# A change to a kernel

A Trainium2 kernel in raw Bass. Each change is traced through the code before it is run; then its result is given, and at the end why.

## The inputs

From the reference program:

~~~python
kernel_name = 'mk_gnn_preln_d1_gnn_r64_9ec9bb'
~~~

The reference program's inputs, by name, type and shape:

~~~text
x: float32 [10000, 512]
src: int32 [5000]
dst: int32 [5000]
L0_gnn_Wp0: float32 [512, 512]
L0_gnn_bp0: float32 [512]
L0_gnn_Wl0: float32 [512, 512]
L0_gnn_bl0: float32 [512]
L0_gnn_Wr0: float32 [512, 512]
L0_gnn_g0: float32 [512]
L0_gnn_be0: float32 [512]
L0_gnn_Wp1: float32 [512, 512]
L0_gnn_bp1: float32 [512]
L0_gnn_Wl1: float32 [512, 512]
L0_gnn_bl1: float32 [512]
L0_gnn_Wr1: float32 [512, 512]
L0_gnn_g1: float32 [512]
L0_gnn_be1: float32 [512]
L0_gnn_Wp2: float32 [512, 512]
L0_gnn_bp2: float32 [512]
L0_gnn_Wl2: float32 [512, 512]
L0_gnn_bl2: float32 [512]
L0_gnn_Wr2: float32 [512, 512]
~~~

## The kernel

This version passes the check below. Parts that the changes do not touch are left out, as marked.

~~~python
from contextlib import ExitStack
import concourse.bass as bass
from concourse import mybir
P = 128
ALU = mybir.AluOpType
ACT = mybir.ActivationFunctionType
F32 = mybir.dt.float32
F32R = mybir.dt.float32r
BF16 = mybir.dt.bfloat16
# ... lines 10 to 19 stand in the diff
def sweep(eng, count, ring, low, high, body):
    first, end = 1 - low // ring, (count - high) // ring
    def written_out(i):
        body(i // ring, i % ring, lambda d: 0 <= i + d < count)
    for i in range(-high, first * ring):
        written_out(i)
    with eng.Fori(first, end) as j:
        for s in range(ring):
            body(j, s, lambda d: True)
    for i in range(end * ring, count - low):
        written_out(i)
def sage_kernel(nc, x_in, src_in, dst_in, weights, out):
    N, D = x_in.shape
    E = src_in.shape[0]
    K = D // P
    NODE_TILES = -(-N // P)
    LAST_ROWS = N - (NODE_TILES - 1) * P
    EDGE_TILES = -(-E // P)
    EDGES = EDGE_TILES * P
    EDGE_ROWS = E // EDGE_TILES
# ... lines 40 to 45 stand in the diff
            return ctx.enter_context(nc.sbuf_tensor(name, shape, dt))
        def sem(name):
            return ctx.enter_context(nc.semaphore(name))
        def sems(name, n):
            return [sem(f"{name}{i}") for i in range(n)]
        node_x = nc.dram_tensor("node_x", [NODE_TILES * P, D], F32).ap()
        edge_table = nc.dram_tensor("edge_table", [EDGES + 1, D], F32).ap()
        bank = [ctx.enter_context(nc.psum_tensor(f"bank{i}", [P, 512], F32)) for i in range(8)]
        stage = {m: sb(f"stage_{m}", [P, K, D], F32) for m in "plr"}
        w_high = {m: sb(f"w_high_{m}", [P, K, D], F32R) for m in "plr"}
        w_low = {m: sb(f"w_low_{m}", [P, K, D], F32R) for m in "plr"}
        bias_stage = {m: sb(f"bias_stage_{m}", [P, D], F32) for m in "pl"}
        bias = {m: sb(f"bias_{m}", [P, D], F32) for m in "pl"}
# ... lines 59 to 63 left out
        below = sb("below", [P, P], F32)
# ... lines 65 to 71 stand in the diff
        digit_b = sb("digit_b", [P, P], BF16)
        ident_b = sb("ident_b", [P, P], BF16)
        dst_i = sb("dst_i", [P, EDGE_TILES], I32)
        src_i = sb("src_i", [P, EDGE_TILES], I32)
        hi_i = sb("hi_i", [P, EDGE_TILES], I32)
        lo_i = sb("lo_i", [P, EDGE_TILES], I32)
# ... lines 78 to 84 stand in the diff
        start = sb("start", [P, P], F32)
# ... lines 86 to 89 left out
        rank_in_tile = sb("rank_in_tile", [P, EDGE_TILES], F32)
        rank_i = sb("rank_i", [P, EDGE_TILES], I32)
        rank_hi = sb("rank_hi", [P, EDGE_TILES], F32)
        rank_lo = sb("rank_lo", [P, EDGE_TILES], F32)
        edge_count = sb("edge_count", [P, EDGE_TILES], F32)
        sorted_dst_i = sb("sorted_dst_i", [P, EDGE_TILES], I32)
        sorted_dst = sb("sorted_dst", [P, EDGE_TILES], F32)
        sorted_hi = sb("sorted_hi", [P, EDGE_TILES], F32)
        sorted_lo = sb("sorted_lo", [P, EDGE_TILES], F32)
        sorted_src = sb("sorted_src", [P, EDGE_TILES], I32)
        sorted_share = sb("sorted_share", [P, EDGE_TILES], F32)
        dst_row = sb("dst_row", [P, 1 + EDGES], F32)
        hot = dst_row[:, 1:1 + EDGES].bitcast(BF16).rearrange("p (a t c) -> p a t c", a=2, c=P)
# ... lines 103 to 108 left out
        same = sb("same", [P, EDGE_RING, P], F32R)
        carries = sb("carries", [P, EDGE_RING, P], F32)
        h_pre = sb("h_pre", [P, D], F32)
        h_high = sb("h_high", [P, D], F32R)
        h_low = sb("h_low", [P, D], F32R)
        agg = sb("agg", [P, EDGE_RING, K, P], F32)
        agg_high = sb("agg_high", [P, K, P], F32R)
        agg_low = sb("agg_low", [P, K, P], F32R)
# ... lines 117 to 122 stand in the diff
                words = ring * width // (2 if dt == BF16 else 1)
                view = flat[:, at:at + words].bitcast(dt)
                views.append(view.rearrange("p (s c) -> p s c", s=ring))
                at += words
# ... lines 127 to 148 stand in the diff
        in_rstd = sb("in_rstd", [P, NODE_RING], F32)
# ... lines 150 to 155 left out
        w_loaded = {m: sem(f"w_loaded_{m}") for m in "plr"}
        bias_loaded = {m: sem(f"bias_loaded_{m}") for m in "pl"}
        affine_loaded = sem("affine_loaded")
        w_high_done = {m: sem(f"w_high_done_{m}") for m in "plr"}
        w_low_done = {m: sem(f"w_low_done_{m}") for m in "plr"}
        shift_done = sem("shift_done")
        bias_product = {m: sem(f"bias_product_{m}") for m in "pl"}
        bias_done = {m: sem(f"bias_done_{m}") for m in "pl"}
# ... lines 164 to 169 stand in the diff
        hot_done = sem("hot_done")
        counted = sem("counted")
        prep = sem("prep")
        prep_pe = sem("prep_pe")
        lookup_counts = sem("lookup_counts")
        diag_done = sem("diag_done")
        row_done = sem("row_done")
        hot_t_done = sem("hot_t_done")
        in_tile_done = sem("in_tile_done")
        table_copied = sem("table_copied")
        table_added = sem("table_added")
# ... lines 181 to 189 stand in the diff
        srow_done = sem("srow_done")
        srow_copied = sem("srow_copied")
        owner_ready = sem("owner_ready")
        e_idx = sem("e_idx")
        e_gathered = sems("e_gathered", EDGE_RING)
# ... lines 195 to 203 left out
        e_agg = sem("e_agg")
# ... lines 205 to 233 left out
        def reach(eng, s, value):
            if not isinstance(value, int) or value > 0:
                eng.wait_ge(s, value)
        class Phase:
            def __init__(self, l, count, ring):
                self.l, self.count, self.ring = l, count, ring
            def at(self, j, s, d):
                return j * self.ring + (s + d), (s + d) % self.ring, j + (s + d) // self.ring
            def tiles(self, t):
                return t + (self.l * self.count + 1)
# ... lines 244 to 249 stand in the diff
            return Phase(l, NODE_TILES, NODE_RING)
        def all_edge_rows_stored(eng, l):
            for s in range(EDGE_RING):
                eng.wait_ge(e_stored[s], DMA * (l + 1) * (-(-(EDGE_TILES - s) // EDGE_RING)))
# ... lines 254 to 258 left out
        def _(sp):
# ... lines 260 to 291 left out
            for l in range(LAYERS):
# ... lines 293 to 311 left out
                def move_nodes(j, s, alive):
# ... lines 313 to 318 left out
                    if alive(-2):
                        t, slot, turn = ph.at(j, s, -2)
                        last = isinstance(t, int) and t == NODE_TILES - 1 and l == LAYERS - 1
# ... lines 322 to 325 left out
                    if l == LAYERS - 1 and alive(3):
                        t, slot, turn = ph.at(j, s, 3)
                        rows = P if not isinstance(t, int) or t < NODE_TILES - 1 else LAST_ROWS
                        if not isinstance(t, int) or t >= NODE_RING:
                            sp.wait_ge(n_out, ph.tiles(t - NODE_RING))
                        sp.dma_start(residual[0:rows, slot, :], x_in[bass.ds(t * P, rows), :]
# ... lines 332 to 337 stand in the diff
        def _(pool):
            def triangle(buf, compare, sign=1):
                nc.gpsimd.affine_select(out=buf[:], in_=ones[:], compare_op=compare, fill=0.0, base=0,
                                        pattern=[[sign, P]], channel_multiplier=-sign).then_inc(consts, 1)
            nc.gpsimd.memset(dst_i[:], PAD_NODE).then_inc(pads_done, 1)
            nc.gpsimd.memset(src_i[:], 0).then_inc(pads_done, 1)
            nc.gpsimd.memset(ones[:], 1.0).then_inc(memset_done, 1)
            pool.wait_ge(memset_done, 1)
            triangle(ident, ALU.is_equal)
            triangle(below, ALU.is_gt, -1)
            triangle(above, ALU.is_gt)
            triangle(upto, ALU.is_ge)
            nc.gpsimd.iota(column_no[:], pattern=[[1, P]], base=0, channel_multiplier=0,
# ... lines 351 to 373 stand in the diff
                        return j + (s + d) // ring, (s + d) % ring, j * ring + (s + d)
# ... lines 375 to 424 left out
        def _(pe):
            def split_product(psum, a_high, a_low, m):
                for k in range(K):
                    nc.tensor.matmul(psum, a_low[:, k, :], w_high[m][:, k, :], start=(k == 0), stop=False)
                    nc.tensor.matmul(psum, a_high[:, k, :], w_low[m][:, k, :], start=False, stop=False)
                    last = nc.tensor.matmul(psum, a_high[:, k, :], w_high[m][:, k, :],
                                            start=False, stop=(k == K - 1))
                return last
            def shift_product(m, of, l):
# ... lines 434 to 437 left out
                for k in range(K):
                    last = nc.tensor.matmul(bank[6 if m == "p" else 7][:], shift_cols[:, k, :],
# ... lines 440 to 459 stand in the diff
            nc.tensor.matmul(bank[3][:, 0:P], count_lh[:], above[:], start=True, stop=True
                             ).then_inc(prep_pe, 1)
            pe.wait_ge(prep, 6)
# ... lines 463 to 465 left out
            nc.tensor.matmul(bank[5][:, 0:P], ident[:], start[:], start=True, stop=False,
# ... lines 467 to 519 stand in the diff
                    pe.wait_ge(n_summed, NODE_TILES * l)
                    shift_product("p", "p", l)
# ... lines 522 to 528 stand in the diff
                            pe.wait_ge(in_s_done, t + 1)
                        else:
                            pe.wait_ge(e_gathered[slot], ph.slot(slot, turn))
                        reach(pe, e_xt_low, ph.tiles(t - EDGE_BANKS))
                        for k in range(K):
                            last = nc.tensor.transpose(bank[slot % EDGE_BANKS][:, k * P:(k + 1) * P],
                                                       gathered[:, slot, k * P:(k + 1) * P], ident[:])
                        last.then_inc(e_turned, 1)
                    if alive(-2):
                        t, slot, turn = ph.at(j, s, -2)
                        pe.wait_ge(e_agg_low, ph.tiles(t))
                        reach(pe, e_scaled, ph.tiles(t - EDGE_BANKS))
                        split_product(bank[6 + slot % EDGE_BANKS][:], agg_high, agg_low, "l").then_inc(e_product, 1)
                    if alive(-1):
# ... lines 543 to 554 stand in the diff
                        t, slot, turn = ph.at(j, s, 0)
                        pe.wait_ge(e_xt_low, ph.tiles(t))
# ... lines 557 to 563 stand in the diff
                    if alive(2):
# ... lines 565 to 569 left out
                        reach(pe, n_xt_low, ph.tiles(t - NODE_RING))
                        for k in range(K):
                            last = nc.tensor.transpose(bank[slot][:, k * P:(k + 1) * P],
# ... lines 573 to 582 left out
        def _(act):
            act.wait_ge(consts, CONSTS)
            def high_of(m, l, k):
                act.wait_ge(w_loaded[m], DMA * (l + 1))
                if l and m != "l":
                    act.wait_ge(affine_loaded, 2 * DMA * l)
                    scale = gain[:, k:k + 1]
                else:
                    scale = 1.0
                nc.scalar.activation(w_high[m][:, k, :], stage[m][:, k, :], ACT.Identity, scale=scale
                                     ).then_inc(w_high_done[m], 1)
            for m in "plr":
                for k in range(K):
                    high_of(m, 0, k)
            for m in "pl":
                act.wait_ge(bias_loaded[m], DMA)
                nc.scalar.activation(bias[m][:], bias_stage[m][:], ACT.Identity).then_inc(bias_done[m], 1)
# ... lines 600 to 639 stand in the diff
                                     bias=eps[:]).then_inc(in_s_std, 1)
            def in_centre(t, base, slot, buf):
                act.wait_ge(in_s_off, t + (base + 1))
                nc.scalar.activation(buf[:, slot, :], buf[:, slot, :], ACT.Identity,
                                     bias=in_off[:, slot:slot + 1]).then_inc(in_s_done, 1)
            for l in range(LAYERS):
# ... lines 646 to 649 left out
                def edge_step(j, s, alive):
# ... lines 651 to 662 left out
                    if alive(-2):
# ... lines 664 to 666 left out
                        nc.scalar.activation(edge_out[:, slot, :], bank[6 + slot % EDGE_BANKS][:], ACT.Identity,
                                             scale=sorted_share[:, bass.ds(t, 1)]).then_inc(e_scaled, 1)
                    if alive(-1):
                        t, slot, turn = ph.at(j, s, -1)
                        act.wait_ge(e_agg, ph.tiles(t))
                        reach(act, e_product, ph.tiles(t - 1))
                        nc.scalar.activation(agg_high[:], agg[:, slot], ACT.Identity).then_inc(e_agg_high, 1)
                    if alive(0):
                        t, slot, turn = ph.at(j, s, 0)
# ... lines 676 to 684 stand in the diff
                def node_step(j, s, alive):
                    if alive(2):
                        t, slot, turn = ph.at(j, s, 2)
                        act.wait_ge(n_turned, ph.tiles(t))
                        reach(act, n_product, ph.tiles(t - NODE_RING))
# ... lines 690 to 717 left out
        def _(dve):
# ... lines 719 to 728 left out
            def shifted_bias(m, l):
                dve.wait_ge(bias_loaded[m], DMA * (l + 1))
                dve.wait_ge(bias_product[m], l)
                V.tensor_tensor(bias[m][:], bank[6 if m == "p" else 7][:], bias_stage[m][:], ALU.add
                                ).then_inc(bias_done[m], 1)
            dve.wait_ge(graph_loaded, 2 * DMA)
            V.tensor_scalar(hi_i[:], dst_i[:], 7, None, ALU.arith_shift_right).then_inc(digits, 1)
            V.tensor_scalar(lo_i[:], dst_i[:], 127, None, ALU.bitwise_and).then_inc(digits, 1)
            V.tensor_copy(dst_f[:], dst_i[:]).then_inc(digits, 1)
            dve.wait_ge(digits, 4)
# ... lines 739 to 752 stand in the diff
            dve.wait_ge(prep, 2)
            V.tensor_reduce(tile_start[:], bank[2][:, 0:P], mybir.AxisListType.X, ALU.add).then_inc(prep, 1)
            V.tensor_reduce(column_total[:], count_hl[:], mybir.AxisListType.X, ALU.add).then_inc(prep, 1)
            dve.wait_ge(prep, 4)
            V.tensor_scalar(start[:], bank[3][:, 0:P], tile_start[:], None, ALU.add).then_inc(prep, 1)
            V.tensor_scalar(total_cols[:], ones[:], column_total[:], None, ALU.mult).then_inc(prep, 1)
            for s in range(RANK_RING):
                V.tensor_scalar(lookup[:, s, P:2 * P], count_hl[:], -float(HALF), None, ALU.add).then_inc(lookup_counts, 1)
            dve.wait_ge(prep_pe, 3)
            V.tensor_scalar(has_edges[:], count_lh[:], 0.0, None, ALU.is_gt).then_inc(prep, 1)
            V.tensor_scalar(owner_f[:], bank[4][:, 0:P], -1.0 - BIAS_ROW, None, ALU.add).then_inc(prep, 1)
            dve.wait_ge(prep, 8)
# ... lines 765 to 798 stand in the diff
            dve.wait_ge(rank_digits, 4)
# ... lines 800 to 821 stand in the diff
            V.tensor_copy(sorted_dst[:], field[1]).then_inc(sorted_copied, 1)
            V.reciprocal(sorted_share[:], field[2]).then_inc(sorted_copied, 1)
            dve.wait_ge(sorted_copied, 3)
            V.tensor_scalar(hi_i[:], sorted_dst_i[:], 7, None, ALU.arith_shift_right).then_inc(sorted_copied, 1)
            V.tensor_scalar(lo_i[:], sorted_dst_i[:], 127, None, ALU.bitwise_and).then_inc(sorted_copied, 1)
            dve.wait_ge(sorted_copied, 5)
# ... lines 828 to 846 stand in the diff
                V.bn_aggr(out_mean[:, slot, :], in_s[:, slot, :]).then_inc(done, 1)
# ... lines 848 to 862 left out
            for l in range(LAYERS):
                if l:
# ... lines 865 to 870 stand in the diff
                        in_scale(t, 0, slot)
# ... lines 872 to 877 stand in the diff
                                        ALU.is_equal).then_inc(e_masks, 1)
# ... lines 879 to 885 left out
                    if alive(1):
# ... lines 887 to 890 left out
                        xt_low_of(l, slot, slot % EDGE_BANKS).then_inc(e_xt_low, 1)
# ... lines 892 to 896 left out
                    if alive(-1):
# ... lines 898 to 904 stand in the diff
                            dve.wait_ge(e_masks, ph.tiles(t))
                            for k in range(K):
# ... lines 907 to 913 stand in the diff
                                        ).then_inc(e_agg_low, 1)
                    if alive(0):
                        t, slot, turn = ph.at(j, s, 0)
                        dve.wait_ge(e_projected, ph.tiles(t))
                        reach(dve, e_h_low, ph.tiles(t - 1))
                        if l == 0:
                            dve.wait_ge(in_s_rstd, t + 1)
                            last = V.scalar_tensor_tensor(
                                out=h_pre[:], in0=bank[2 + slot % EDGE_BANKS][:], scalar=in_rstd[:, slot:slot + 1],
                                in1=bias["p"][:], op0=ALU.mult, op1=ALU.add)
                        else:
                            last = V.tensor_tensor(h_pre[:], bank[2 + slot % EDGE_BANKS][:], bias["p"][:], ALU.add)
# ... lines 926 to 1025 left out
        return nc.dram_tensor(name, a.shape, mybir.dt.from_np(a.dtype), kind="ExternalInput").ap()
# ... lines 1027 to 1045 left out
~~~

## The check

Each version is built for the chip and then run in the instruction-level simulator with its race detector on. The run must end, and the outputs must be finite and agree with the reference within bounds. A version can fail by a data race, a semaphore race, a deadlock, NaN or inf, wrong values, a read of memory that it has not written, or a refusal by the build. The simulator fills memory that was never written with NaN and refuses most reads of bytes that still belong to an earlier tile. The race detector takes semaphore waits and drains, with what follows from them, as order. Queue order serves between TensorE's matmuls and transposes, except in the row-tile case below; on another engine it does not order a compute instruction's write after an earlier compute instruction's read, whatever the distance. It also counts as data races, when nothing orders them, two engines on one PSUM bank and 32-partition quadrant, reads included; two matmuls from different row tiles of one tiling mode into one bank and quadrant; and two Pool instructions in which different Q7 cores both read or both write the same 16 partitions, the cores being counted from each operand's start partition. A wait on an engine's compute instruction covers its earlier compute instructions. Most reads of SBUF or PSUM bytes last written under another tensor's name are refused, padding included.

## Change 1, to the kernel above

~~~diff
--- before.py
+++ after.py
@@ -10,10 +10,12 @@
 I32 = mybir.dt.int32
 EPS = 1e-5
 LAYERS = 3
-CONSTS = 14
+CONSTS = 12
 DMA = 16
 RANK_RING = 4
 RANK_BANKS = 2
+CHUNK = 4
+CHUNKS = 2
 EDGE_RING = 4
 EDGE_BANKS = 2
 NODE_RING = 4
@@ -40,6 +42,9 @@
     PAD_NODE = NODE_TILES * P
     BIAS_ROW = EDGES
     HALF = EDGES // 2
+    STEP = CHUNK * CHUNKS
+    STEPS = EDGE_TILES // STEP
+    assert EDGE_TILES % STEP == 0
     assert D == 512 and EDGE_ROWS * EDGE_TILES == E and EDGE_ROWS <= P and NODE_TILES < P and HALF < 4096
     with ExitStack() as ctx:
         def sb(name, shape, dt):
@@ -65,7 +70,6 @@
         above = sb("above", [P, P], F32)
         upto = sb("upto", [P, P], F32)
         column_no = sb("column_no", [P, P], F32)
-        column_no_b = sb("column_no_b", [P, P], BF16)
         partition_no = sb("partition_no", [P, 1], F32)
         eps = sb("eps", [P, 1], F32)
         ones_b = sb("ones_b", [P, P], BF16)
@@ -78,7 +82,7 @@
         dst_f = sb("dst_f", [P, EDGE_TILES], F32)
         hi_f = sb("hi_f", [P, EDGE_TILES], F32)
         lo_f = sb("lo_f", [P, EDGE_TILES], F32)
-        src_f = sb("src_f", [P, EDGE_TILES], F32)
+        edge_values = sb("edge_values", [P, EDGE_TILES, 3], F32)
         count_lh = sb("count_lh", [P, P], F32)
         count_hl = sb("count_hl", [P, P], F32)
         minus_half = sb("minus_half", [P, 1], F32)
@@ -117,6 +121,11 @@
         edge_out = sb("edge_out", [P, EDGE_RING, D], F32)
         xt_high = sb("xt_high", [P, NODE_RING, K, P], F32R)
         xt_low = sb("xt_low", [P, NODE_RING, K, P], F32R)
+        x_tile = sb("x_tile", [P, NODE_RING, D], F32)
+        residual = sb("residual", [P, NODE_RING, D], F32)
+        owner_idx = sb("owner_idx", [P, NODE_RING], I32)
+        edge_row = sb("edge_row", [P, NODE_RING, D], F32)
+        y = sb("y", [P, NODE_RING, D], F32)
         def carve(buf, shapes):
             flat, at, views = buf[:].rearrange(buf_axes[len(buf[:].shape)]), 0, []
             for ring, width, dt in shapes:
@@ -127,22 +136,17 @@
             assert at <= EDGE_RING * D
             return views
         buf_axes = {3: "p a b -> p (a b)", 4: "p a b c -> p (a b c)"}
-        diag_hi, diag_lo, unused = carve(edge_out, [
-            (RANK_RING, P, BF16),
-            (RANK_RING, P, BF16),
+        diag_hi, diag_lo, unused = carve(y, [
+            (STEP, P, BF16),
+            (STEP, P, BF16),
             (3 * RANK_RING, P, BF16)])
         hot_t, lookup = carve(xt_high, [
             (RANK_RING, P, F32R),
             (RANK_RING, 2 * P, F32R)])
-        place, place_tile, placed = carve(agg, [
-            (RANK_RING, P, F32),
-            (RANK_RING, EDGE_TILES, F32),
-            (RANK_RING, 3 * EDGE_TILES, F32)])
-        x_tile = sb("x_tile", [P, NODE_RING, D], F32)
-        residual = sb("residual", [P, NODE_RING, D], F32)
-        owner_idx = sb("owner_idx", [P, NODE_RING], I32)
-        edge_row = sb("edge_row", [P, NODE_RING, D], F32)
-        y = sb("y", [P, NODE_RING, D], F32)
+        place, = carve(agg, [(STEP, P, F32)])
+        place_tile, placed = carve(edge_out, [
+            (STEP, EDGE_TILES, F32),
+            (STEP, 3 * EDGE_TILES, F32)])
         in_stats = sb("in_stats", [P, NODE_RING, 6], F32)
         in_mean = sb("in_mean", [P, NODE_RING, 2], F32)
         in_std = sb("in_std", [P, NODE_RING], F32)
@@ -164,6 +168,7 @@
         bias_stored = sem("bias_stored")
         consts = sem("consts")
         memset_done = sem("memset_done")
+        rows_cleared = sem("rows_cleared")
         pads_done = sem("pads_done")
         graph_loaded = sem("graph_loaded")
         digits = sem("digits")
@@ -181,9 +186,9 @@
         looked_up = sem("looked_up")
         rank_read = sem("rank_read")
         rank_digits = sem("rank_digits")
-        place_done = sem("place_done")
+        place_tile_done = sem("place_tile_done")
         placed_done = sem("placed_done")
-        sorted_tile = sem("sorted_tile")
+        sorted_chunk = sem("sorted_chunk")
         sorted_copied = sem("sorted_copied")
         sorted_ready = sem("sorted_ready")
         sdiag_done = sem("sdiag_done")
@@ -244,6 +249,10 @@
             def slot(self, slot, turn):
                 per_layer = -(-(self.count - slot) // self.ring)
                 return turn * DMA + (self.l * per_layer + 1) * DMA
+        def over_tiles(row, count=CHUNK):
+            return row.rearrange("p (t c) -> p t c", t=1).to_broadcast([P, count, row.shape[1]])
+        def over_columns(values, columns=P):
+            return values.rearrange("p (t c) -> p t c", c=1).to_broadcast([P, values.shape[1], columns])
         def edges(l):
             return Phase(l, EDGE_TILES, EDGE_RING)
         def nodes(l):
@@ -332,6 +341,8 @@
                                      ).then_inc(n_residual[slot], DMA)
                 if l:
                     all_nodes_stored(sp, l - 1)
+                else:
+                    sp.wait_ge(rows_cleared, 2)
                 sweep(sp, NODE_TILES, NODE_RING, -2, 5, move_nodes)
             all_nodes_stored(sp, LAYERS - 1)
         @block.gpsimd
@@ -351,23 +362,41 @@
                            allow_small_or_imprecise_dtypes=True).then_inc(consts, 1)
             nc.gpsimd.iota(partition_no[:], pattern=[[1, 1]], base=0, channel_multiplier=1,
                            allow_small_or_imprecise_dtypes=True).then_inc(consts, 1)
-            pool.wait_ge(consts, 5)
-            nc.gpsimd.tensor_copy(column_no_b[:], column_no[:]).then_inc(consts, 1)
             nc.gpsimd.memset(eps[:], EPS).then_inc(consts, 1)
             nc.gpsimd.memset(ones_b[:], 1.0).then_inc(consts, 1)
             nc.gpsimd.memset(digit_b[:], float(P)).then_inc(consts, 1)
+            nc.gpsimd.memset(minus_half[:], -float(HALF)).then_inc(consts, 1)
             nc.gpsimd.memset(ident_b[:], 0.0).then_inc(memset_done, 1)
             pool.wait_ge(memset_done, 2)
             nc.gpsimd.affine_select(out=ident_b[:], in_=ident_b[:], compare_op=ALU.not_equal, fill=1.0, base=0,
                                     pattern=[[1, P]], channel_multiplier=-1).then_inc(consts, 1)
             nc.gpsimd.memset(minus_half[:], -float(HALF)).then_inc(consts, 1)
-            nc.gpsimd.memset(x_tile[:], 0.0).then_inc(consts, 1)
-            nc.gpsimd.memset(residual[:], 0.0).then_inc(consts, 1)
-            for m in "plr":
+            pool.wait_ge(digits, 6)
+            pool.wait_ge(consts, CONSTS)
+            def diagonals(j, c, first):
+                chunk, slots = j * CHUNKS + c, slice(c * CHUNK, (c + 1) * CHUNK)
+                tiles = bass.ds(chunk * CHUNK, CHUNK)
+                if not first:
+                    pool.wait_ge(row_done, (chunk - (CHUNKS - 1)) * CHUNK)
+                for diag, digit in ((diag_hi, hi_f), (diag_lo, lo_f)):
+                    last = nc.gpsimd.tensor_tensor(diag[:, slots, :], over_tiles(ident_b[:]),
+                                                   over_columns(digit[:, tiles]), ALU.mult)
+                last.then_inc(diag_done, 1)
+            def low_halves(m):
                 for k in range(K):
                     pool.wait_ge(w_high_done[m], k + 1)
                     nc.gpsimd.tensor_tensor(w_low[m][:, k, :], stage[m][:, k, :], w_high[m][:, k, :].bitcast(F32),
                                             ALU.subtract).then_inc(w_low_done[m], 1)
+            for c in range(CHUNKS):
+                diagonals(0, c, True)
+            low_halves("p")
+            low_halves("l")
+            with pool.Fori(1, STEPS) as j:
+                for c in range(CHUNKS):
+                    diagonals(j, c, False)
+            low_halves("r")
+            nc.gpsimd.memset(x_tile[:], 0.0).then_inc(rows_cleared, 1)
+            nc.gpsimd.memset(residual[:], 0.0).then_inc(rows_cleared, 1)
             def indexed(count, ring, ahead, low, copy, issue, also=None):
                 def step(j, s, alive):
                     def tile(d):
@@ -440,20 +469,23 @@
                                             stage[of][:, k, :], start=(k == 0), stop=(k == K - 1))
                 last.then_inc(bias_product[m], 1)
             pe.wait_ge(consts, CONSTS)
-            def count_tile(t, first, last):
-                pe.wait_ge(hot_done, t + 1)
-                hot_hi, hot_lo = (hot[:, a, bass.ds(t, 1), :].rearrange("p t c -> p (t c)") for a in range(2))
-                nc.tensor.matmul(bank[0][:, 0:P], hot_lo, hot_hi, start=first, stop=last, skip_group_check=True)
-                nc.tensor.matmul(bank[1][:, 0:P], hot_hi, hot_lo, start=first, stop=last, skip_group_check=True
-                                 ).then_inc(counted, 1)
-            count_tile(0, True, False)
-            for t in range(1, RANK_RING):
-                count_tile(t, False, False)
-            with pe.Fori(1, EDGE_TILES // RANK_RING - 1) as j:
-                for s in range(RANK_RING):
-                    count_tile(j * RANK_RING + s, False, False)
-            for t in range(EDGE_TILES - RANK_RING, EDGE_TILES):
-                count_tile(t, False, t == EDGE_TILES - 1)
+            def count_chunk(chunk, first, last):
+                pe.wait_ge(hot_done, chunk + 1)
+                for i in range(CHUNK):
+                    t = bass.ds(chunk * CHUNK + i, 1)
+                    hot_hi, hot_lo = (hot[:, a, t, :].rearrange("p t c -> p (t c)") for a in range(2))
+                    start, stop = first and i == 0, last and i == CHUNK - 1
+                    nc.tensor.matmul(bank[0][:, 0:P], hot_lo, hot_hi, start=start, stop=stop, skip_group_check=True)
+                    done = nc.tensor.matmul(bank[1][:, 0:P], hot_hi, hot_lo, start=start, stop=stop,
+                                            skip_group_check=True)
+                done.then_inc(counted, 1)
+            for c in range(CHUNKS):
+                count_chunk(c, c == 0, False)
+            with pe.Fori(1, STEPS - 1) as j:
+                for c in range(CHUNKS):
+                    count_chunk(j * CHUNKS + c, False, False)
+            for c in range(CHUNKS):
+                count_chunk((STEPS - 1) * CHUNKS + c, False, c == CHUNKS - 1)
             pe.wait_ge(prep, 2)
             nc.tensor.matmul(bank[2][:, 0:P], above[:], count_hl[:], start=True, stop=True
                              ).then_inc(prep_pe, 1)
@@ -467,53 +499,44 @@
                              skip_group_check=True).then_inc(table_added, 1)
             def rank_step(j, s, alive):
                 if alive(1):
-                    t, slot = j * RANK_RING + (s + 1), (s + 1) % RANK_RING
-                    pe.wait_ge(diag_done, t + 1)
+                    t, slot = j * STEP + (s + 1), (s + 1) % STEP
+                    if slot % CHUNK == 0:
+                        pe.wait_ge(diag_done, j * CHUNKS + ((s + 1) // CHUNK + 1))
                     reach(pe, in_tile_done, t - 1)
+                    reach(pe, hot_t_done, t - 1)
                     row = bank[slot % RANK_BANKS]
+                    hot_hi = hot[:, 0, bass.ds(t, 1), :].rearrange("p t c -> p (t c)")
                     nc.tensor.matmul(row[:, 0:P], ones_b[:], diag_lo[:, slot, :], start=True, stop=False)
                     nc.tensor.matmul(row[:, 0:P], digit_b[:], diag_hi[:, slot, :], start=False, stop=True)
-                    nc.tensor.matmul(row[:, P:2 * P], ones_b[:], diag_hi[:, slot, :], start=True,
-                                     stop=True).then_inc(row_done, 1)
+                    nc.tensor.matmul(bank[6 + slot % RANK_BANKS][:, 0:P], hot_hi, ident_b[:], start=True, stop=True
+                                     ).then_inc(row_done, 1)
                 if alive(0):
-                    t, slot = j * RANK_RING + s, s
+                    t, slot = j * STEP + s, s % RANK_RING
+                    pe.wait_ge(table_copied, t + 1)
+                    hot_hi, hot_lo = (hot[:, a, bass.ds(t, 1), :].rearrange("p t c -> p (t c)") for a in range(2))
+                    nc.tensor.matmul(bank[5][:, 0:P], hot_hi, hot_lo, start=False,
+                                     stop=False, skip_group_check=True).then_inc(table_added, 1)
                     pe.wait_ge(hot_t_done, t + 1)
-                    pe.wait_ge(table_copied, t + 1)
                     reach(pe, rank_read, t - 1)
                     nc.tensor.matmul(bank[2 + slot % RANK_BANKS][:, 0:2 * P], hot_t[:, slot, :],
                                      lookup[:, slot, :], start=True, stop=True
                                      ).then_inc(looked_up, 1)
-                    hot_hi, hot_lo = (hot[:, a, bass.ds(t, 1), :].rearrange("p t c -> p (t c)") for a in range(2))
-                    nc.tensor.matmul(bank[5][:, 0:P], hot_hi, hot_lo, start=False,
-                                     stop=False, skip_group_check=True).then_inc(table_added, 1)
-            sweep(pe, EDGE_TILES, RANK_RING, 0, 1, rank_step)
-            def sort_tile(j, s, first, last):
-                t = j * RANK_RING + s
-                pe.wait_ge(place_done, t + 1)
-                pe.wait_ge(placed_done, t + 1)
-                nc.tensor.matmul(bank[4][:, 0:3 * EDGE_TILES], place[:, s, :],
-                                 placed[:, s, :], start=first, stop=last,
-                                 skip_group_check=True).then_inc(sorted_tile, 1)
-            for s in range(RANK_RING):
-                sort_tile(0, s, s == 0, False)
-            with pe.Fori(1, EDGE_TILES // RANK_RING - 1) as j:
-                for s in range(RANK_RING):
-                    sort_tile(j, s, False, False)
-            for s in range(RANK_RING):
-                sort_tile(EDGE_TILES // RANK_RING - 1, s, False, s == RANK_RING - 1)
-            def spread_tile(j, s, first):
-                t = j * RANK_RING + s
-                pe.wait_ge(sdiag_done, t + 1)
-                if not first or s >= RANK_BANKS:
-                    pe.wait_ge(srow_copied, t - 1)
-                nc.tensor.matmul(bank[6 + s % RANK_BANKS][:, 0:P], ones_b[:], diag_lo[:, s, :], start=True, stop=False)
-                nc.tensor.matmul(bank[6 + s % RANK_BANKS][:, 0:P], digit_b[:], diag_hi[:, s, :], start=False, stop=True
-                                 ).then_inc(srow_done, 1)
-            for s in range(RANK_RING):
-                spread_tile(0, s, True)
-            with pe.Fori(1, EDGE_TILES // RANK_RING) as j:
-                for s in range(RANK_RING):
-                    spread_tile(j, s, False)
+            sweep(pe, EDGE_TILES, STEP, 0, 1, rank_step)
+            def sort_chunk(j, c, first, last):
+                pe.wait_ge(placed_done, j * CHUNKS + (c + 1))
+                for i in range(CHUNK):
+                    slot = c * CHUNK + i
+                    done = nc.tensor.matmul(bank[4][:, 0:3 * EDGE_TILES], place[:, slot, :], placed[:, slot, :],
+                                            start=first and i == 0, stop=last and i == CHUNK - 1,
+                                            skip_group_check=True)
+                done.then_inc(sorted_chunk, 1)
+            for c in range(CHUNKS):
+                sort_chunk(0, c, c == 0, False)
+            with pe.Fori(1, STEPS - 1) as j:
+                for c in range(CHUNKS):
+                    sort_chunk(j, c, False, False)
+            for c in range(CHUNKS):
+                sort_chunk(STEPS - 1, c, False, c == CHUNKS - 1)
             for l in range(LAYERS):
                 ph = edges(l)
                 if l:
@@ -522,7 +545,17 @@
                     shift_product("l", "r", l)
                 for m in "pl":
                     pe.wait_ge(w_low_done[m], K * (l + 1))
+                def sum_bank(slot):
+                    return bank[4 if l == 0 else 4 + slot % EDGE_BANKS]
                 def edge_step(j, s, alive):
+                    if l == 0 and alive(2):
+                        t, slot, turn = ph.at(j, s, 2)
+                        pe.wait_ge(sdiag_done, t + 1)
+                        reach(pe, srow_copied, t)
+                        cols = slice(slot * P, (slot + 1) * P)
+                        nc.tensor.matmul(bank[5][:, cols], ones_b[:], diag_lo[:, slot, :], start=True, stop=False)
+                        nc.tensor.matmul(bank[5][:, cols], digit_b[:], diag_hi[:, slot, :], start=False, stop=True
+                                         ).then_inc(srow_done, 1)
                     if alive(1):
                         t, slot, turn = ph.at(j, s, 1)
                         if l == 0:
@@ -543,12 +576,12 @@
                         t, slot, turn = ph.at(j, s, -1)
                         pe.wait_ge(e_masks, ph.tiles(t))
                         pe.wait_ge(e_h_low, ph.tiles(t))
-                        reach(pe, e_agg, ph.tiles(t - EDGE_BANKS))
+                        reach(pe, e_agg, ph.tiles(t - (1 if l == 0 else EDGE_BANKS)))
                         for k in range(K):
                             cols = slice(k * P, (k + 1) * P)
-                            nc.tensor.matmul(bank[4 + slot % EDGE_BANKS][:, cols], h_low[:, cols], same[:, slot, :],
+                            nc.tensor.matmul(sum_bank(slot)[:, cols], h_low[:, cols], same[:, slot, :],
                                              start=True, stop=False)
-                            last = nc.tensor.matmul(bank[4 + slot % EDGE_BANKS][:, cols], h_high[:, cols],
+                            last = nc.tensor.matmul(sum_bank(slot)[:, cols], h_high[:, cols],
                                                     same[:, slot, :], start=False, stop=True)
                         last.then_inc(e_summed, 1)
                     if alive(0):
@@ -557,7 +590,7 @@
                         reach(pe, e_h_pre, ph.tiles(t - EDGE_BANKS))
                         split_product(bank[2 + slot % EDGE_BANKS][:], xt_high[:, slot], xt_low[:, slot], "p"
                                       ).then_inc(e_projected, 1)
-                sweep(pe, EDGE_TILES, EDGE_RING, -2, 1, edge_step)
+                sweep(pe, EDGE_TILES, EDGE_RING, -2, 2 if l == 0 else 1, edge_step)
                 ph = nodes(l)
                 pe.wait_ge(w_low_done["r"], K * (l + 1))
                 def node_step(j, s, alive):
@@ -600,40 +633,20 @@
             act.wait_ge(digits, 6)
             act.wait_ge(lookup_counts, RANK_RING)
             def rank_step(j, s, alive):
-                if alive(2):
-                    t, slot = j * RANK_RING + (s + 2), (s + 2) % RANK_RING
-                    reach(act, row_done, t - (RANK_RING - 1))
-                    nc.scalar.activation(diag_hi[:, slot, :], ident_b[:], ACT.Identity, scale=hi_f[:, bass.ds(t, 1)])
-                    nc.scalar.activation(diag_lo[:, slot, :], ident_b[:], ACT.Identity, scale=lo_f[:, bass.ds(t, 1)]
-                                         ).then_inc(diag_done, 1)
                 if alive(0):
-                    t, slot = j * RANK_RING + s, s
+                    t, slot = j * STEP + s, s % RANK_RING
                     act.wait_ge(table_added, t + 1)
                     reach(act, looked_up, t - (RANK_RING - 1))
                     nc.scalar.activation(lookup[:, slot, 0:P], bank[5][:, 0:P], ACT.Identity, bias=minus_half[:]
                                          ).then_inc(table_copied, 1)
-            sweep(act, EDGE_TILES, RANK_RING, 0, 2, rank_step)
-            def bring(j, s, first):
-                t = j * RANK_RING + s
-                act.wait_ge(place_done, t + 1)
-                if not first:
-                    act.wait_ge(sorted_tile, t - (RANK_RING - 1))
-                for i, values in ((1, dst_f), (2, edge_count)):
-                    last = nc.scalar.activation(placed[:, s, i * EDGE_TILES:(i + 1) * EDGE_TILES], place_tile[:, s, :], ACT.Identity,
-                                                scale=values[:, bass.ds(t, 1)])
-                last.then_inc(placed_done, 1)
-            for s in range(RANK_RING):
-                bring(0, s, True)
-            with act.Fori(1, EDGE_TILES // RANK_RING) as j:
-                for s in range(RANK_RING):
-                    bring(j, s, False)
-            def copy_row(t, bank_no):
-                act.wait_ge(srow_done, t + 1)
-                nc.scalar.activation(dst_row[:, bass.ds(t * P + 1, P)], bank[bank_no][:, 0:P], ACT.Identity
-                                     ).then_inc(srow_copied, 1)
-            with act.Fori(0, EDGE_TILES // RANK_RING) as j:
-                for s in range(RANK_RING):
-                    copy_row(j * RANK_RING + s, 6 + s % RANK_BANKS)
+                if alive(1):
+                    t, slot = j * STEP + (s + 1), (s + 1) % RANK_RING
+                    act.wait_ge(row_done, t + 1)
+                    reach(act, looked_up, t - (RANK_RING - 1))
+                    nc.scalar.activation(hot_t[:, slot, :], bank[6 + slot % RANK_BANKS][:, 0:P], ACT.Identity
+                                         ).then_inc(hot_t_done, 1)
+            sweep(act, EDGE_TILES, STEP, 0, 1, rank_step)
+            act.wait_ge(sorted_copied, 7)
             def in_std_of(t, base, slot):
                 act.wait_ge(in_s_mean, t + (base + 1))
                 nc.scalar.activation(in_std[:, slot:slot + 1], in_mean[:, slot, 1:2], ACT.Sqrt,
@@ -676,9 +689,21 @@
                         act.wait_ge(e_h_pre, ph.tiles(t))
                         reach(act, e_summed, ph.tiles(t - 1))
                         nc.scalar.activation(h_high[:], h_pre[:], ACT.Relu).then_inc(e_h_high, 1)
+                    if l == 0 and alive(2):
+                        t, slot, turn = ph.at(j, s, 2)
+                        act.wait_ge(srow_done, t + 1)
+                        nc.scalar.activation(dst_row[:, bass.ds(t * P + 1, P)], bank[5][:, slot * P:(slot + 1) * P],
+                                             ACT.Identity).then_inc(srow_copied, 1)
+                    if l == 0 and alive(3):
+                        t, slot, turn = ph.at(j, s, 3)
+                        reach(act, srow_done, t - (EDGE_RING - 1))
+                        nc.scalar.activation(diag_hi[:, slot, :], ident_b[:], ACT.Identity,
+                                             scale=sorted_hi[:, bass.ds(t, 1)])
+                        nc.scalar.activation(diag_lo[:, slot, :], ident_b[:], ACT.Identity,
+                                             scale=sorted_lo[:, bass.ds(t, 1)]).then_inc(sdiag_done, 1)
                     if l and isinstance(j, int) and 0 <= j * EDGE_RING + s < K:
                         high_of("r", l, j * EDGE_RING + s)
-                sweep(act, EDGE_TILES, EDGE_RING, -2, 2 if l == 0 else 1, edge_step)
+                sweep(act, EDGE_TILES, EDGE_RING, -2, 3 if l == 0 else 1, edge_step)
                 act.wait_ge(e_projected, EDGE_TILES * (l + 1))
                 act.wait_ge(e_product, EDGE_TILES * (l + 1))
                 ph = nodes(l)
@@ -739,14 +764,14 @@
             V.tensor_copy(hi_f[:], hi_i[:]).then_inc(digits, 1)
             V.tensor_copy(lo_f[:], lo_i[:]).then_inc(digits, 1)
             dve.wait_ge(digits, 6)
-            with dve.Fori(0, EDGE_TILES // RANK_RING) as j:
-                for s in range(RANK_RING):
-                    t = bass.ds(j * RANK_RING + s, 1)
+            with dve.Fori(0, STEPS) as j:
+                for c in range(CHUNKS):
+                    t = bass.ds(j * STEP + c * CHUNK, CHUNK)
                     for a, digit in enumerate((hi_f, lo_f)):
-                        last = V.tensor_scalar(hot[:, a, t, :].rearrange("p t c -> p (t c)"), column_no_b[:],
-                                               digit[:, t], None, ALU.is_equal)
+                        last = V.tensor_tensor(hot[:, a, t, :], over_tiles(column_no[:]), over_columns(digit[:, t]),
+                                               ALU.is_equal)
                     last.then_inc(hot_done, 1)
-            dve.wait_ge(counted, EDGE_TILES)
+            dve.wait_ge(counted, STEPS * CHUNKS)
             V.tensor_copy(count_lh[:], bank[0][:, 0:P]).then_inc(prep, 1)
             V.tensor_copy(count_hl[:], bank[1][:, 0:P]).then_inc(prep, 1)
             dve.wait_ge(prep_pe, 2)
@@ -765,34 +790,33 @@
             V.tensor_tensor(owner_f2[:], owner_f[:], has_edges[:], ALU.mult).then_inc(prep, 1)
             dve.wait_ge(prep, 9)
             V.tensor_scalar(owner[:], owner_f2[:], float(BIAS_ROW), None, ALU.add).then_inc(owner_ready, 1)
-            V.tensor_copy(src_f[:], src_i[:]).then_inc(prep, 1)
+            V.tensor_copy(edge_values[:, :, 0], src_i[:]).then_inc(prep, 1)
+            V.tensor_copy(edge_values[:, :, 1], dst_f[:]).then_inc(prep, 1)
             def rank_step(j, s, alive):
                 if alive(1):
-                    t, slot = j * RANK_RING + (s + 1), (s + 1) % RANK_RING
-                    col = bass.ds(t, 1)
+                    t, slot = j * STEP + (s + 1), (s + 1) % RANK_RING
                     dve.wait_ge(row_done, t + 1)
-                    reach(dve, looked_up, t - (RANK_RING - 1))
-                    V.tensor_scalar(hot_t[:, slot, :], bank[slot % RANK_BANKS][:, P:2 * P], partition_no[:], None,
-                                    ALU.is_equal).then_inc(hot_t_done, 1)
-                    V.scalar_tensor_tensor(out=unused[:, slot, :], in0=bank[slot % RANK_BANKS][:, 0:P], scalar=dst_f[:, col],
-                                           in1=below[:], op0=ALU.is_equal, op1=ALU.mult,
-                                           accum_out=rank_in_tile[:, col]).then_inc(in_tile_done, 1)
+                    V.scalar_tensor_tensor(out=unused[:, slot, :], in0=bank[slot % RANK_BANKS][:, 0:P],
+                                           scalar=dst_f[:, bass.ds(t, 1)], in1=below[:], op0=ALU.is_equal,
+                                           op1=ALU.mult, accum_out=rank_in_tile[:, bass.ds(t, 1)]
+                                           ).then_inc(in_tile_done, 1)
                 if alive(0):
-                    t, slot = j * RANK_RING + s, s
+                    t, slot = j * STEP + s, s % RANK_RING
                     col = bass.ds(t, 1)
                     dve.wait_ge(looked_up, t + 1)
                     for i, found in enumerate((rank_start, edge_count)):
                         last = V.scalar_tensor_tensor(
-                            out=unused[:, (1 + i) * RANK_RING + slot, :], in0=bank[2 + slot % RANK_BANKS][:, i * P:(i + 1) * P], scalar=1.0,
+                            out=unused[:, (1 + i) * RANK_RING + slot, :],
+                            in0=bank[2 + slot % RANK_BANKS][:, i * P:(i + 1) * P], scalar=1.0,
                             in1=hot[:, 1, col, :].rearrange("p t c -> p (t c)"), op0=ALU.mult, op1=ALU.mult,
                             accum_out=found[:, col])
                     last.then_inc(rank_read, 1)
-            sweep(dve, EDGE_TILES, RANK_RING, 0, 1, rank_step)
+            sweep(dve, EDGE_TILES, STEP, 0, 1, rank_step)
             dve.wait_ge(rank_read, EDGE_TILES)
-            dve.wait_ge(prep, 10)
+            dve.wait_ge(prep, 11)
             V.scalar_tensor_tensor(out=rank_i[:], in0=rank_start[:], scalar=float(HALF), in1=rank_in_tile[:],
                                    op0=ALU.add, op1=ALU.add).then_inc(rank_digits, 1)
-            V.tensor_scalar(edge_count[:], edge_count[:], float(HALF), None, ALU.add).then_inc(rank_digits, 1)
+            V.tensor_scalar(edge_values[:, :, 2], edge_count[:], float(HALF), None, ALU.add).then_inc(rank_digits, 1)
             dve.wait_ge(rank_digits, 2)
             V.tensor_scalar(hi_i[:], rank_i[:], 7, None, ALU.arith_shift_right).then_inc(rank_digits, 1)
             V.tensor_scalar(lo_i[:], rank_i[:], 127, None, ALU.bitwise_and).then_inc(rank_digits, 1)
@@ -800,22 +824,28 @@
             V.tensor_copy(rank_hi[:], hi_i[:]).then_inc(rank_digits, 1)
             V.tensor_copy(rank_lo[:], lo_i[:]).then_inc(rank_digits, 1)
             dve.wait_ge(rank_digits, 6)
-            def find_place(j, s, first):
-                t = j * RANK_RING + s
+            def bring(j, c, first):
+                chunk, slots = j * CHUNKS + c, slice(c * CHUNK, (c + 1) * CHUNK)
+                t = bass.ds(j * STEP + c * CHUNK, CHUNK)
                 if not first:
-                    dve.wait_ge(sorted_tile, t - (RANK_RING - 1))
-                V.tensor_scalar(placed[:, s, 0:EDGE_TILES], column_no[:, 0:EDGE_TILES], rank_hi[:, bass.ds(t, 1)],
-                                src_f[:, bass.ds(t, 1)], ALU.is_equal, ALU.mult)
-                V.tensor_scalar(place_tile[:, s, :], column_no[:, 0:EDGE_TILES], rank_hi[:, bass.ds(t, 1)], None,
+                    dve.wait_ge(sorted_chunk, chunk - (CHUNKS - 1))
+                V.tensor_tensor(place_tile[:, slots, :], over_tiles(column_no[:, 0:EDGE_TILES]),
+                                over_columns(rank_hi[:, t], EDGE_TILES), ALU.is_equal).then_inc(place_tile_done, 1)
+                V.tensor_tensor(place[:, slots, :], over_tiles(column_no[:]), over_columns(rank_lo[:, t]),
                                 ALU.is_equal)
-                V.tensor_scalar(place[:, s, :], column_no[:], rank_lo[:, bass.ds(t, 1)], None, ALU.is_equal
-                                ).then_inc(place_done, 1)
-            for s in range(RANK_RING):
-                find_place(0, s, True)
-            with dve.Fori(1, EDGE_TILES // RANK_RING) as j:
-                for s in range(RANK_RING):
-                    find_place(j, s, False)
-            dve.wait_ge(sorted_tile, EDGE_TILES)
+                dve.wait_ge(place_tile_done, chunk + 1)
+                V.tensor_tensor(
+                    placed[:, slots, :].rearrange("p t (v c) -> p t v c", v=3),
+                    place_tile[:, slots, :].rearrange("p t (v c) -> p t v c", v=1)
+                    .to_broadcast([P, CHUNK, 3, EDGE_TILES]),
+                    edge_values[:, t, :].rearrange("p t (v c) -> p t v c", c=1)
+                    .to_broadcast([P, CHUNK, 3, EDGE_TILES]), ALU.mult).then_inc(placed_done, 1)
+            for c in range(CHUNKS):
+                bring(0, c, True)
+            with dve.Fori(1, STEPS) as j:
+                for c in range(CHUNKS):
+                    bring(j, c, False)
+            dve.wait_ge(sorted_chunk, STEPS * CHUNKS)
             field = [bank[4][:, i * EDGE_TILES:(i + 1) * EDGE_TILES] for i in range(3)]
             V.tensor_copy(sorted_src[:], field[0]).then_inc(sorted_ready, 1)
             V.tensor_copy(sorted_dst_i[:], field[1]).then_inc(sorted_copied, 1)
@@ -828,19 +858,6 @@
             V.tensor_copy(sorted_hi[:], hi_i[:]).then_inc(sorted_copied, 1)
             V.tensor_copy(sorted_lo[:], lo_i[:]).then_inc(sorted_copied, 1)
             dve.wait_ge(sorted_copied, 7)
-            def spread(j, s, first):
-                t = j * RANK_RING + s
-                if not first:
-                    dve.wait_ge(srow_done, t - (RANK_RING - 1))
-                for buf, digit in ((diag_hi, sorted_hi), (diag_lo, sorted_lo)):
-                    last = V.tensor_scalar(buf[:, s, :], ident_b[:], digit[:, bass.ds(t, 1)], None, ALU.mult)
-                last.then_inc(sdiag_done, 1)
-            for s in range(RANK_RING):
-                spread(0, s, True)
-            with dve.Fori(1, EDGE_TILES // RANK_RING) as j:
-                for s in range(RANK_RING):
-                    spread(j, s, False)
-            dve.wait_ge(srow_copied, EDGE_TILES)
             def stats(buf, out_stats, slot, done):
                 V.bn_stats(out_stats[:, slot, :], buf[:, slot, :]).then_inc(done, 1)
             def moments(out_mean, in_s, slot, done):
@@ -865,6 +882,8 @@
                     shifted_bias("l", l)
                     shifted_bias("p", l)
                 ph = edges(l)
+                def sum_bank(slot):
+                    return bank[4 if l == 0 else 4 + slot % EDGE_BANKS]
                 def edge_step(j, s, alive):
                     if l == 0 and alive(1):
                         t, slot, turn = ph.at(j, s, 1)
@@ -872,6 +891,8 @@
                     if alive(0):
                         t, slot, turn = ph.at(j, s, 0)
                         reach(dve, e_summed, ph.tiles(t - EDGE_RING))
+                        if l == 0:
+                            dve.wait_ge(srow_copied, t + 1)
                         row = dst_row[:, bass.ds(t * P + 1, P)]
                         V.tensor_scalar(same[:, slot, :], row, sorted_dst[:, bass.ds(t, 1)], None, ALU.is_equal)
                         V.tensor_scalar(carries[:, slot, :], row, dst_row[:, bass.ds(t * P, 1)], None,
@@ -898,7 +919,7 @@
                         t, slot, turn = ph.at(j, s, -1)
                         dve.wait_ge(e_summed, ph.tiles(t))
                         if isinstance(t, int) and t == 0:
-                            V.tensor_copy(agg[:, slot].rearrange("p k m -> p (k m)"), bank[4 + slot % EDGE_BANKS][:]
+                            V.tensor_copy(agg[:, slot].rearrange("p k m -> p (k m)"), sum_bank(slot)[:]
                                           ).then_inc(e_agg, 1)
                         else:
                             dve.wait_ge(e_agg, ph.tiles(t - 1))
@@ -907,7 +928,7 @@
                                 last = V.scalar_tensor_tensor(
                                     out=agg[:, slot, k, :], in0=carries[:, slot, :],
                                     scalar=agg[:, (slot - 1) % EDGE_RING, k, P - 1:P],
-                                    in1=bank[4 + slot % EDGE_BANKS][:, k * P:(k + 1) * P], op0=ALU.mult, op1=ALU.add)
+                                    in1=sum_bank(slot)[:, k * P:(k + 1) * P], op0=ALU.mult, op1=ALU.add)
                             last.then_inc(e_agg, 1)
                         dve.wait_ge(e_agg_high, ph.tiles(t))
                         V.tensor_tensor(agg_low[:], agg[:, slot], agg_high[:].bitcast(F32), ALU.subtract
~~~

### Trace

1. Hunks in order.
- `CONSTS` 14 to 12; `CHUNK=4`, `CHUNKS=2`, `STEP=8`, `STEPS`.
- `column_no_b` removed; `src_f` becomes `edge_values` [P, EDGE_TILES, 3].
- `diag_hi`, `diag_lo`, `unused` carved from `y`; `place` from `agg`; `place_tile`, `placed` from `edge_out`.
- Semaphores `rows_cleared`, `place_tile_done`, `sorted_chunk`; broadcast helpers.
- SP waits `rows_cleared >= 2` before layer-0 nodes.
- Pool: a second `minus_half` memset; `diagonals`; row memsets moved last.
- PE: chunked count and sort; `hot_t` through banks 6/7; spread into bank 5 in layer 0; `sum_bank`.
- ACT: copies `hot_t`; builds the sorted diagonals and `dst_row` in the edge loop.
- DVE: chunked one-hots, `bring`, wait on `srow_copied`.

2. Count of `consts`. Old code: 4 triangles, 2 iotas, `column_no_b`, `eps`, `ones_b`, `digit_b`, `ident_b`, `minus_half`, `x_tile`, `residual` = 14, which agrees with the old constant. New code: triangles 1-4, iotas 5-6, `eps` 7, `ones_b` 8, `digit_b` 9, added `minus_half` 10, `ident_b` select 11, the retained context line `nc.gpsimd.memset(minus_half[:], -float(HALF)).then_inc(consts, 1)` 12. Total 12 = `CONSTS`, the final value, so no wait on it is ambiguous and none hangs.

3. Neighbours of the added memset. The Pool sequence is:
- `memset(minus_half[:], ...)` (write 1, increments `consts`)
- `memset(ident_b[:], 0.0).then_inc(memset_done, 1)`
- `pool.wait_ge(memset_done, 2)`
- `affine_select` on `ident_b`
- `memset(minus_half[:], ...)` (write 2)

Are the two writes of the same bytes unordered? `memset_done` reaches 2 only from the `ones` memset and the `ident_b` memset. The check states that a wait on an engine's compute instruction covers its earlier compute instructions; write 1 precedes the `ident_b` memset, so `pool.wait_ge(memset_done, 2)` places write 1 before write 2. Both start at partition 0, same cores. Readers wait `consts >= 12`. Closed.

4. Carve sizes, limit `EDGE_RING * D` = 2048 words. `y`: 8·128/2 + 8·128/2 + 12·128/2 = 512+512+768 = 1792. `agg`: 1024. `edge_out`: 32·EDGE_TILES, fitting for EDGE_TILES ≤ 64; `HALF < 4096` gives EDGES < 8192, so EDGE_TILES ≤ 63, and the new assert needs a multiple of 8. The old loops only required a multiple of 4.

5. Pool `diagonals`. Chunk c writes slots 4c..4c+3 after `digits >= 6` and `consts >= 12`. Chunk 2 (j=1, c=0) waits `row_done >= 4`: PE tiles 0-3 done, which read slots 0-3. Chunk 3 waits 8. PE at t=0 (s=-1, slot 0) waits `diag_done >= 0·2 + 0 + 1` = 1; at t=4 (s=3), 2; at j=0, s=7, t=8, slot 0: 8//4+1 = 3, chunk 2. Cycle question: `low_halves("p")` and `("l")` wait on ACT's `high_of`, which runs at ACT's start and needs only weights and `consts`. No cycle. The first operand is `ident_b` broadcast, in SBUF, legal for Pool; both inputs start at partition 0.

6. Banks 6/7 and `hot_t`. PE tile t overwrites `bank[6 + slot % 2]` after `hot_t_done >= t-1`, the ACT copy of tile t-2. ACT writes `hot_t[slot]` after `row_done >= t+1` and `looked_up >= t-3`, the read of tile t-4. `row` bank t%2 is guarded by `in_tile_done >= t-1`. Values: `hot_hi.T @ ident_b` gives [h, e] = (hi[e]==h), the same as the old `is_equal` against `partition_no`. ACT writes float32r in `high_of` already; here the source is PSUM, which ACT reads at any dtype.

7. Bank 5 in the rank loop. ACT step i: copy table (needs `table_added >= t+1`), then `hot_t` of t+1. PE step i: tile t+1 rows, then waits `table_copied >= t+1`, adds into bank 5, then waits `hot_t_done >= t+1`. Trip 0: `table_added` is 1 from the `start` matmul; ACT copies; PE adds, making 2; `hot_t_done` 1 came from ACT step -1. ACT's next read waits for the add; PE's next add waits for the copy. They alternate without overlap. `lookup[slot]` rewrite is held by `looked_up >= t-3`.

8. Sort. DVE chunk 2 waits `sorted_chunk >= 1` before rewriting slots 0-3 of `place`, `placed`; its rewrite of `place_tile` follows through PE's wait on `placed_done` for chunk 0. `placed_done` is on the last DVE instruction, so it covers `place`. `edge_values` fields 0, 1 are `prep` increments 10 and 11: copies 2, reduces 2, two scalars 2, two more 2, `owner_f2` 1 make 9, so 11 is right. Field 2 is covered by `rank_digits >= 2`. Field order src, dst, count matches the old layout.

9. Spread in layer 0. ACT's `act.wait_ge(sorted_copied, 7)` precedes reads of `sorted_hi/lo`, and follows DVE's rank loop and all PE reads of the diagonals. ACT rewrites slot t%4 after `srow_done >= t-3`. PE writes bank 5 for tile t after `srow_copied >= t`, so ACT's read of tile t-1 in that bank is finished; ACT reads after `srow_done >= t+1`. Each group's `start=True` clears bits only after the previous group ended. Cycle: PE step i needs `sdiag_done` i+3 (ACT step i-1, tile i+2) and `srow_copied` i+2 (ACT step i-1, tile i+1, needing PE step i-1). All point to earlier steps.

10. `dst_row` over `hot`. Writes follow `srow_done`, hence PE's rank reads and, through `sorted_copied`, DVE's. DVE at tile t reads columns t·128..t·128+128 after `srow_copied >= t+1`; ACT's write of tile t+1 starts at (t+1)·128+1, disjoint. The writer of column 0 is not printed.

11. `sum_bank`. Layer 0 uses bank 4 alone; PE waits `e_agg >= tiles(t-1)`, DVE's read of the previous sum. First write follows DVE's field reads through `e_masks`. Entering layer 1, `pe.wait_ge(n_summed, NODE_TILES * l)` waits for DVE's node sums, which DVE issues after its last layer-0 edge read of bank 4.

12. `y` reuse and row memsets. The diagonals and `unused` live in `y` until ACT/PE finish the layer-0 spread; ACT waits `e_projected`, `e_product` before nodes. The first node write of `y` is left out. `x_tile` and `residual` are cleared before SP's node loads by `rows_cleared >= 2`; Pool's own later gathers sit behind the memsets in lines not printed. `edge_out` is rewritten by ACT after `sorted_copied >= 7`, past `sorted_chunk` final.

13. Weighing. No printed line yields a race, hang or wrong value: the duplicate `minus_half` write is closed by `pool.wait_ge(memset_done, 2)` and keeps the count at 12. The riskiest new access is PE writing bank 5 beside ACT's read of it, closed by `reach(pe, srow_copied, t)`. Remaining exposure lies in the broadcast operands and the omitted node code. The forecast is a pass.

Verdict before the run: it passes the check (chance of passing: 66 in 100).

### Result

The version passed the check.

## Why change 1 passed

A near version failed with a data race:

~~~text
PsumBankConflict: PSUM bank conflict (core 0): DVE READ(bank0) and the earlier Activation READ(bank0) both use PSUM bank 0, partitions 0-31, and nothing orders them: the earlier instruction is Activation instruction #15 and engine DVE is only synchronized with Activation instructions through #0.
Prior Instruction I-5766 : ACT Activation wait:S[row_done]>=1 out=[dt.float32r@xt_high_set:[[2048, 128], [1, 128]]] in=[dt.float32@bank0_set+128:[[512, 128], [1, 128]], 0, 1, 0] func=ActivationFunctionType.Identity  update:S[hot_t_done]++1
[cut]
~~~

From that version to this one:

~~~diff
--- before.py
+++ after.py
@@ -509,5 +509,5 @@
                     nc.tensor.matmul(row[:, 0:P], ones_b[:], diag_lo[:, slot, :], start=True, stop=False)
                     nc.tensor.matmul(row[:, 0:P], digit_b[:], diag_hi[:, slot, :], start=False, stop=True)
-                    nc.tensor.matmul(row[:, P:2 * P], hot_hi, ident_b[:], start=True, stop=True
+                    nc.tensor.matmul(bank[6 + slot % RANK_BANKS][:, 0:P], hot_hi, ident_b[:], start=True, stop=True
                                      ).then_inc(row_done, 1)
                 if alive(0):
@@ -552,5 +552,5 @@
                         t, slot, turn = ph.at(j, s, 2)
                         pe.wait_ge(sdiag_done, t + 1)
-                        reach(pe, srow_copied, t - (EDGE_RING - 1))
+                        reach(pe, srow_copied, t)
                         cols = slice(slot * P, (slot + 1) * P)
                         nc.tensor.matmul(bank[5][:, cols], ones_b[:], diag_lo[:, slot, :], start=True, stop=False)
@@ -644,5 +644,5 @@
                     act.wait_ge(row_done, t + 1)
                     reach(act, looked_up, t - (RANK_RING - 1))
-                    nc.scalar.activation(hot_t[:, slot, :], bank[slot % RANK_BANKS][:, P:2 * P], ACT.Identity
+                    nc.scalar.activation(hot_t[:, slot, :], bank[6 + slot % RANK_BANKS][:, 0:P], ACT.Identity
                                          ).then_inc(hot_t_done, 1)
             sweep(act, EDGE_TILES, STEP, 0, 1, rank_step)
@@ -690,6 +690,6 @@
                         reach(act, e_summed, ph.tiles(t - 1))
                         nc.scalar.activation(h_high[:], h_pre[:], ACT.Relu).then_inc(e_h_high, 1)
-                    if l == 0 and alive(1):
-                        t, slot, turn = ph.at(j, s, 1)
+                    if l == 0 and alive(2):
+                        t, slot, turn = ph.at(j, s, 2)
                         act.wait_ge(srow_done, t + 1)
                         nc.scalar.activation(dst_row[:, bass.ds(t * P + 1, P)], bank[5][:, slot * P:(slot + 1) * P],
~~~

The weakest place was moving the `hot_t` copy from DVE to ACT. In the old kernel DVE read both `bank[slot % RANK_BANKS][:, P:2 * P]` and `[:, 0:P]`, so the row bank had one reading engine. After the change both ACT and DVE start on `row_done >= t + 1`, and neither waits for the other's read.

The deciding rule comes from the check and from the Trainium skill, "PSUM — Partial Sum Buffer": two engines on one bank and 32-partition quadrant collide, read against read and at disjoint columns included.

The near version left the product in `row[:, P:2 * P]`. Its message names that pair: a DVE read of `bank0` and ACT's I-5766, which waits `row_done>=1`, reads `bank0_set+128` and updates `hot_t_done`. The DVE side is the `rank_in_tile` read of `[:, 0:P]`, the only DVE read of bank 0 in the printed rank loop.

This version sends the product to `bank[6 + slot % RANK_BANKS][:, 0:P]` and ACT copies from there. In the rank loop DVE reads banks 0 to 3 and ACT reads 5, 6 and 7. PE reuses bank 6 or 7 only after `reach(pe, hot_t_done, t - 1)`, the copy of tile t-2, and bank 0 or 1 after `reach(pe, in_tile_done, t - 1)`. On a chip: not run.

The trace in hindsight. One detail of step 5 is false: for t=0 `sweep` calls the body with j=-1, s=7, not s=-1, so the wait is -1·2 + 8//4 + 1; the value 1 stands. Step 6 covers the deciding lines: it traced `hot_t` through `bank[6 + slot % 2]` and checked both reuse waits, but it never set ACT's read against DVE's read after the same `row_done` value, so the reason for the separate banks went unstated. Step 13 ranked bank 5 as the riskiest access; the near run reported the reader pair on bank 0. The two bank 5 hunks of the diff, the `srow_copied` wait and ACT's `alive(2)`, are not borne out by that message either way.

Steps 10 and 12 rested on unprinted matter: the writer of column 0 of `dst_row`, the first node write of `y` and Pool's later gathers. The result settles that the `STEP` assert holds, that the broadcast operands build, and that the simulator found no race there.

To carry over. When a PSUM read moves from one engine to another, list the banks each engine reads after the same semaphore value; two engines released together need different banks or quadrants, or a wait between them, even for reads of disjoint columns.
